# Routed low-rank AdaLN feed-forward with masked columns by Winograd block products

A Trainium2 kernel in raw Bass, and a series of changes to it. Each change is traced through the code, then its result is given.

The kernel treats 2048 tokens as `NPAIR` = 8 pairs of 128-row tiles and multiplies each pair by a folded weight with seven Winograd block products, adding low-rank and bias terms. Each operand is split into a high and a low part: Activation copies the high part, the vector engine subtracts it, and the tensor engine runs three matmuls for each partial product in `three`. Even pairs use PSUM banks 0 to 3 and odd pairs banks 4 to 7, named `BANK_X`, `BANK_Y`, `BANK_V` and `BANK_W`. Activation copies partial sums from PSUM into `u`; the vector engine adds the rest, masks, and adds into the `nat` tiles that the sync queue loads and stores. Counting semaphores order everything, and the last pair has its own tail, in which the `BANK_Y` product is computed, added and stored by quarters, the second of them in bank 1.

## The inputs

The reference program's inputs, by name, type and shape:

~~~text
x: float32 [8, 256, 1024]
itok_B_0_7: int32 [8]
L0_cond_W: float32 [1024, 1024]
L0_cond_Wr: float32 [8, 1024]
L0_cond_A: float32 [8, 16, 1024]
L0_cond_B: float32 [8, 1024, 16]
L0_ffn_weight: float32 [1024, 1024]
L0_ffn_bias: float32 [1024]
L0_ffn_centroids: float32 [64, 1024]
L0_ffn_assignments: int32 [1024]
~~~

## The kernel

This version passes the check below. Parts that the changes do not touch are left out, as marked.

~~~python
from contextlib import ExitStack
import concourse.bass as bass
from concourse import mybir
ALU = mybir.AluOpType
ACT = mybir.ActivationFunctionType
AX_X = mybir.AxisListType.X
F32 = mybir.dt.float32
F32R = mybir.dt.float32r
BF16 = mybir.dt.bfloat16
I32 = mybir.dt.int32
U32 = mybir.dt.uint32
P = 128
HALF = 512
QUARTER = HALF // 2
LANG_BIAS = 5.0
SCALING = 2.0
THRESHOLD = 0.01
TEMPERATURE = 0.1
NB, S, D, O, FO = 8, 256, 1024, 1024, 1024
E, R, C = 8, 16, 64
ER = E * R
NT = NB * S // P
NPAIR = NT // 2
KD = D // P
KO = O // P
KG = KD + 1
KH = KD // 2
AW = ER + E
AWG = AW + C
A1 = (HALF - C) // 2
A2 = (HALF - A1) // 2
PIECES = 4
JP = KO // PIECES
R11, R21, R22, T1, T2, T3, T4 = range(7)
S1, S2, S3, S4 = range(4)
ROUTER_STEPS = 11
SOFT_STEPS = 7
WARM_UP = 24
BANK_G = [3, 2]
BANK_AW = [0, 4]
BANK_HGT = 6
BANK_X, BANK_Y, BANK_V, BANK_W = range(4)
def adaln_ffn_kernel(nc, x, xt, ids, w9, awt, v1, v2, bias, assign, out):
    x_t = x.rearrange("b s d -> (b s) d")
    out_t = out.rearrange("b s d -> (b s) d")
    with ExitStack() as ctx:
        def sb(name, shape, dt, stack=ctx):
            return stack.enter_context(nc.sbuf_tensor(name, shape, dt))
        def sb_split(name, shape, stack=ctx):
            with nc.sbuf_tensor(name + "_raw", shape, F32) as raw:
                pass
            return raw, sb(name + "_lo", shape, F32R, stack)
        def sem(name):
            return ctx.enter_context(nc.semaphore(name))
        ident = sb("ident", [P, P], F32)
        gb_hi = sb("gb_hi", [P, C], F32R)
        gb_lo = sb("gb_lo", [P, C], F32R)
        onehot_a = sb("onehot_a", [C, FO], BF16)
        iota8 = sb("iota8", [P, E], F32)
        pidx = sb("pidx", [P, 1], F32)
        lang_bias = sb("lang_bias", [P, NB, E], F32)
        ones_b = sb("ones_b", [P, P], BF16)
# ... lines 63 to 135 left out
        ps = ctx.enter_context(nc.psum_tensor("ps", [P, 8, HALF], F32))
        def ps_aw(n):
            at = BANK_AW[n % 2]
            return ps[:, at:at + 2, :]
# ... lines 140 to 223 left out
        def blocks_before(q):
            return q + 1 if q < KG else KG + 2 * (q - KG) + 2
        def chunk_number(n, c):
            return KG + 2 * n + c + 1
        @block.sync
        def _(sp):
            def flat(tile):
                return tile.rearrange("p k t -> p (k t)")
            def load_w(q):
                b = q % 2
                if q <= KG:
                    if q >= 2:
                        sp.wait_ge(w_split, q - 1)
                    sp.dma_start(flat(wraw[b][:]), w9[W9[q]]).then_inc(w_landed[b], 16)
                else:
                    sp.wait_ge(g_ready, blocks_before(q - 2))
                    sp.dma_start(flat(w_in_place[b][:]), w9[W9[q]]).then_inc(w_landed[b], 16)
            def load_xt(c, tile):
                sp.dma_start(flat(xt_raw[c][:]), xt[tile]).then_inc(xt_landed[c], 16)
            def load_v1(p):
                sp.dma_start(flat(vt1_raw[:, JP * p:JP * p + JP, :]), v1[p]).then_inc(v1_landed[p], 16)
            def load_v2(p):
                sp.dma_start(flat(vt2_raw[:, JP * p:JP * p + JP, :]), v2[p]).then_inc(v2_landed[p], 16)
            def load_nat(i, c):
                s = i % 2
                if i >= 2:
                    sp.wait_ge(out_stored[s][c], 16 * (i // 2))
                sp.dma_start(nat[s][c][:], x_t[(2 * i + c) * P:(2 * i + c + 1) * P, :]).then_inc(nat_landed[s][c], 16)
            def store(i, c):
                s = i % 2
                sp.wait_ge(result[c], i + 1)
                sp.dma_start(out_t[(2 * i + c) * P:(2 * i + c + 1) * P, :], nat[s][c][:]).then_inc(out_stored[s][c], 16)
            half = KO // 2 * P
            sp.dma_start(flat(wraw[0][:, 0:KO // 2, :]), w9[0, :, 0:half]).then_inc(b0_landed, 16)
            load_v1(0)
            sp.dma_start(flat(wraw[0][:, KO // 2:KO, :]), w9[0, :, half:2 * half]).then_inc(w_landed[0], 16)
            load_v1(1)
            load_v1(2)
# ... lines 262 to 271 left out
            load_v2(3)
            sp.dma_start(flat(awt_raw[:]), awt).then_inc(awt_landed, 16)
            load_w(7)
            sp.dma_start(ids_raw[:], ids.partition_broadcast(P)).then_inc(ids_landed, 16)
            sp.dma_start(as_raw[:], assign.partition_broadcast(C)).then_inc(assign_landed, 16)
            load_w(8)
            load_w(9)
# ... lines 279 to 281 left out
            for n in range(1, NPAIR):
                sp.wait_ge(aw_ready[0], n)
                load_xt(0, 2 * n)
                load_w(n + KG + 1)
                sp.wait_ge(aw_ready[1], n)
                load_xt(1, 2 * n + 1)
            sp.wait_ge(aw_ready[0], NPAIR)
            load_xt(0, 0)
            sp.wait_ge(aw_ready[1], NPAIR)
            load_xt(1, 1)
            sp.dma_start(bias_row[:], bias.partition_broadcast(P)).then_inc(bias_landed, 16)
            sp.wait_ge(g_ready, blocks_before(2 * KG - 1))
            for i in range(2):
                for c in range(2):
                    load_nat(i, c)
            for i in range(NPAIR):
                if i + 1 < NPAIR:
                    sp.wait_ge(s_made, i + 1)
                    sp.wait_ge(sa_split, i + 1)
                    load_xt(0, 2 * i + 2)
                    sp.wait_ge(s22_split, i + 1)
                    load_xt(1, 2 * i + 3)
                if i >= 1:
                    store(i - 1, 0)
                    store(i - 1, 1)
                    if i + 1 < NPAIR:
                        load_nat(i + 1, 0)
                        load_nat(i + 1, 1)
            i = NPAIR - 1
            store(i, 1)
            parts = [slice(HALF, FO), slice(0, QUARTER), slice(QUARTER, HALF)]
            for n, cols in enumerate(parts):
                sp.wait_ge(result[0], i + 2 + n)
                sp.dma_start(out_t[2 * i * P:(2 * i + 1) * P, cols],
                             nat[i % 2][0][:, cols]).then_inc(out_stored[i % 2][0], 16)
            for s in range(2):
                for c in range(2):
                    sp.wait_ge(out_stored[s][c], 16 * (NPAIR // 2 + (2 if s == i % 2 and c == 0 else 0)))
        @block.gpsimd
        def _(pool):
            nc.gpsimd.memset(ident[:], 0.0).then_inc(const_ready, 1)
            pool.wait_ge(const_ready, 1)
            nc.gpsimd.affine_select(out=ident[:], in_=ident[:], compare_op=ALU.not_equal, fill=1.0, base=0,
                                    pattern=[[-1, P]], channel_multiplier=1).then_inc(const_ready, 1)
            nc.gpsimd.iota(iota8[:], [[1, E]], base=0, channel_multiplier=0,
                           allow_small_or_imprecise_dtypes=True).then_inc(const_ready, 1)
            nc.gpsimd.iota(pidx[:], [[0, 1]], base=0, channel_multiplier=1,
                           allow_small_or_imprecise_dtypes=True).then_inc(const_ready, 1)
            nc.gpsimd.memset(ones_b[:], 1.0).then_inc(const_ready, 1)
        def raw_of(kb, cols):
            at = slice(R11, T3 + 1, T3) if kb % 2 == 0 else slice(R21, R22 + 1)
            return gop_raw[:, at, kb // 2, cols]
        def chunk_cols(c):
            return slice(A1 + c * A2, A1 + (c + 1) * A2)
        @block.scalar
        def _(act):
            def copy(dst, src):
                return nc.scalar.activation(dst, src, ACT.Copy)
            def split_w(q):
                b = q % 2
                if q >= 2:
                    act.wait_ge(g_ready, blocks_before(q - 2))
                act.wait_ge(w_landed[b], 16 * (q // 2 + 1))
                copy(w_hi[b][:], (wraw if q <= KG else w_in_place)[b][:]).then_inc(w_hi_done, 1)
            def split_v1(p):
                act.wait_ge(v1_landed[p], 16)
                j = slice(JP * p, JP * p + JP)
                copy(vt1_hi[:, j, :], vt1_raw[:, j, :]).then_inc(v1_hi, 1)
            def split_v2(p):
                act.wait_ge(v2_landed[p], 16)
                j = slice(JP * p, JP * p + JP)
                copy(vt2_hi[:, j, :], vt2_raw[:, j, :]).then_inc(v2_hi, 1)
            def r_part(jj, cols, number):
                act.wait_ge(g_evicted, number)
                copy(gop_hi_r[:, :, jj, cols], gop_raw[:, 0:3, jj, cols]).then_inc(r_hi, 1)
            def t_part(jj):
                act.wait_ge(t_made, KH + jj + 1)
                copy(gop_hi_t[:, :, jj, :], gop_raw[:, T1:T4 + 1, jj, :]).then_inc(t_hi, 1)
            h = KO // 2
            act.wait_ge(b0_landed, 16)
# ... lines 362 to 369 left out
            def split_x(c, n):
                act.wait_ge(xt_landed[c], 16 * (n + 1))
                if n == 0:
                    act.wait_ge(w_split, KG + c)
                else:
                    act.wait_ge(aw_ready[c], n)
                copy(xt_hi[c][:], xt_raw[c][:]).then_inc(xt_hi_done[c], 1)
            for m in range(KG):
# ... lines 378 to 385 left out
                copy(gb3_raw[:, 0:2, 0:A1] if m == 0 else raw_of(m - 1, slice(0, A1)), halves)
                copy(gb_hi[:] if m == 0 else aw_hi[:, m - 1, AW:AWG], src[:, 2 * A1:HALF]).then_inc(g_evicted, 1)
                if 2 <= m < 2 + PIECES:
                    split_v2(m - 2)
# ... lines 390 to 396 left out
            def evict(n, c):
                act.wait_ge(g_ready, chunk_number(n, c))
                halves = ps[:, BANK_G[c], 0:2 * A2].rearrange("p (h f) -> p h f", h=2)
                copy(raw_of(n, chunk_cols(c)) if n < KD else gb3_raw[:, 0:2, chunk_cols(c)],
                     halves).then_inc(g_evicted, 1)
            def router_exp(n):
                act.wait_ge(router, ROUTER_STEPS * n + 4)
                nc.scalar.activation(e2[:], diff[:], ACT.Exp).then_inc(e2_ready, 1)
            def keep_hgt(n):
                act.wait_ge(hgt_ready, n + 1)
                if n == 0:
                    act.wait_ge(setup_step, 7)
                copy(hgt_all[:, 2 * n * P:(2 * n + 2) * P], ps_hgt).then_inc(hgt_stored, 1)
                if n >= 1:
                    act.wait_ge(logits_ready, n)
                copy(hgt_hi[:], ps_hgt).then_inc(hgt_hi_done, 1)
            def softmax_exp(n):
                act.wait_ge(soft, SOFT_STEPS * n + 2)
                if n >= 1:
                    act.wait_ge(soft, SOFT_STEPS * (n - 1) + 5)
                for c in range(2):
                    nc.scalar.activation(ex[:, c, :], ps_aw(n)[:, c, AW:AWG], ACT.Exp, bias=negb[:, c:c + 1],
                                         scale=1.0 / TEMPERATURE, accum_out=esum[:, c:c + 1]).then_inc(exp_done, 1)
            for n in range(NPAIR):
# ... lines 421 to 433 left out
                if n >= 1:
                    softmax_exp(n - 1)
            def keep(dst, bank, i, free, kept):
                if i >= 1:
                    act.wait_ge(free, i)
                copy(u[:, dst, :], ps[:, 4 * (i % 2) + bank, :]).then_inc(kept, 1)
            def hi_a(i):
                act.wait_ge(xt_landed[0], 16 * (NPAIR + i + 1))
                if i == 0:
                    act.wait_ge(g_ready, blocks_before(2 * KG - 2))
                else:
                    act.wait_ge(l1_used, i)
                copy(sl_a_hi[:], xt_raw[0][:]).then_inc(sa_hi, 1)
            def hi_22(i):
                act.wait_ge(xt_landed[1], 16 * (NPAIR + i + 1))
                if i == 0:
                    act.wait_ge(g_ready, blocks_before(2 * KG - 1))
                else:
                    act.wait_ge(l22_used, i)
                copy(sl_22_hi[:], xt_raw[1][:, 1::2, :]).then_inc(s22_hi, 1)
            def hi_s(i):
                act.wait_ge(s_made, i + 1)
                if i == 0:
                    act.wait_ge(g_ready, blocks_before(2 * KG - 1))
                else:
                    act.wait_ge(w_bank, 2 * i)
                copy(sl_s_hi[:], s_raw[:]).then_inc(ss_hi, 1)
            def hi_hgm(i):
                if i == 0:
                    act.wait_ge(aw_ready[1], NPAIR)
                if i >= 2:
                    act.wait_ge(w_bank, 2 * (i - 1))
                copy(hgm_hi[i % 2][:], hgt_all[:, 2 * i * P:(2 * i + 2) * P]).then_inc(hgm_hi_done, 1)
            hi_a(0)
            r_part(KH - 1, slice(A1, HALF), chunk_number(KD - 1, 1))
# ... lines 469 to 475 left out
            for i in range(NPAIR):
                hi_s(i)
                act.wait_ge(x_bank, 3 * i + 1)
                keep(0, BANK_X, i, result[0], p1_kept)
                if i == 0:
# ... lines 481 to 501 left out
        def _(dve):
            def rest(dst, src, hi):
                return nc.vector.tensor_tensor(dst, src, hi.bitcast(F32), ALU.subtract)
            def minus(dst, a, b):
                return nc.vector.tensor_tensor(dst, a, b, ALU.subtract)
            def split_w(q):
                b = q % 2
                dve.wait_ge(w_hi_done, q + 1)
                rest(w_lo[b][:], (wraw if q <= KG else w_in_place)[b][:], w_hi[b][:]).then_inc(w_split, 1)
            def split_v1(p):
                dve.wait_ge(v1_hi, p + 1)
                j = slice(JP * p, JP * p + JP)
                rest(vt1_lo[:, j, :], vt1_raw[:, j, :], vt1_hi[:, j, :]).then_inc(v1_split, 1)
            def split_v2(p):
                dve.wait_ge(v2_hi, p + 1)
                j = slice(JP * p, JP * p + JP)
                rest(vt2_lo[:, j, :], vt2_raw[:, j, :], vt2_hi[:, j, :]).then_inc(v2_split, 1)
            def t_sums(k, jj, cols, number):
                g = gop_raw[:, :, jj, cols]
                dve.wait_ge(g_evicted, number)
                minus(g[:, T1, :], g[:, T3, :], g[:, R11, :]).then_inc(t_step, 1)
                dve.wait_ge(t_step, 3 * k + 1)
                minus(g[:, T3, :], g[:, R22, :], g[:, T3, :]).then_inc(t_step, 1)
                minus(g[:, T2, :], g[:, R22, :], g[:, T1, :]).then_inc(t_step, 1)
                dve.wait_ge(t_step, 3 * k + 3)
                minus(g[:, T4, :], g[:, T2, :], g[:, R21, :]).then_inc(t_made, 1)
            def r_rest(k, jj, cols):
                dve.wait_ge(t_made, k + 1)
                dve.wait_ge(r_hi, k + 1)
                rest(gop_lo[:, 0:3, jj, cols], gop_raw[:, 0:3, jj, cols], gop_hi_r[:, :, jj, cols]).then_inc(gop_split, 1)
            def t_rest(jj):
                dve.wait_ge(t_hi, jj + 1)
                rest(gop_lo[:, T1:T4 + 1, jj, :], gop_raw[:, T1:T4 + 1, jj, :], gop_hi_t[:, :, jj, :]).then_inc(gop_split, 1)
# ... lines 535 to 544 left out
            def split_x(c, n):
                dve.wait_ge(xt_hi_done[c], n + 1)
                rest(xt_lo[c][:], xt_raw[c][:], xt_hi[c][:]).then_inc(xt_split[c], 1)
# ... lines 548 to 587 left out
            def route(n):
# ... lines 589 to 600 left out
                for c in range(2):
                    nc.vector.max_index(idx8[:, c, :], m8[:, c, :], rl[:, c, :]).then_inc(router, 1)
                dve.wait_ge(router, base + 6)
                nc.vector.tensor_tensor(pick[:], iota8[:].unsqueeze(1).unsqueeze(1).broadcast_to([P, 2, 2, E]),
                                        idx8[:, :, 0:2].unsqueeze(3).broadcast_to([P, 2, 2, E]),
                                        ALU.is_equal).then_inc(router, 1)
                dve.wait_ge(e2_ready, n + 1)
                nc.vector.tensor_scalar(den[:], e2[:], 1.0, 1.0 / SCALING, ALU.add, ALU.mult).then_inc(router, 1)
                dve.wait_ge(router, base + 8)
                nc.vector.reciprocal(wts[:, :, 0], den[:]).then_inc(router, 1)
                dve.wait_ge(router, base + 9)
                nc.vector.tensor_tensor(wts[:, :, 1], wts[:, :, 0], e2[:], ALU.mult).then_inc(router, 1)
                dve.wait_ge(router, base + 10)
                nc.vector.tensor_tensor(pick[:], pick[:], wts[:].unsqueeze(3).broadcast_to([P, 2, 2, E]),
                                        ALU.mult).then_inc(router, 1)
                dve.wait_ge(router, base + 11)
                nc.vector.tensor_tensor(gates[:], pick[:, :, 0, :], pick[:, :, 1, :],
                                        ALU.add).then_inc(gates_ready, 1)
                dve.wait_ge(gates_ready, n + 1)
                nc.vector.tensor_tensor(hg[:].rearrange("p c (e r) -> p c e r", r=R),
                                        aw[:, :, 0:ER].rearrange("p c (e r) -> p c e r", r=R),
                                        gates[:].unsqueeze(3).broadcast_to([P, 2, E, R]),
                                        ALU.mult).then_inc(hg_ready, 1)
            def split_hgt(n):
                dve.wait_ge(hgt_hi_done, n + 1)
                rest(hgt_lo[:], hgt_all[:, 2 * n * P:(2 * n + 2) * P], hgt_hi[:]).then_inc(hgt_split, 1)
            def softmax_max(n):
                base = SOFT_STEPS * n
                dve.wait_ge(logits_ready, n + 1)
                nc.vector.tensor_reduce(mx[:], ps_aw(n)[:, :, AW:AWG], AX_X, ALU.max).then_inc(soft, 1)
                dve.wait_ge(soft, base + 1)
                nc.vector.tensor_scalar(negb[:], mx[:], -1.0 / TEMPERATURE, None, ALU.mult).then_inc(soft, 1)
            def softmax_hits(n):
                base = SOFT_STEPS * n
                dve.wait_ge(exp_done, 2 * n + 2)
                nc.vector.reciprocal(rsum[:], esum[:]).then_inc(soft, 1)
                dve.wait_ge(soft, base + 3)
                for c in range(2):
                    nc.vector.tensor_scalar(hits[:, c, :], ex[:, c, :], rsum[:, c:c + 1], THRESHOLD,
                                            ALU.mult, ALU.is_gt).then_inc(soft, 1)
                dve.wait_ge(soft, base + 5)
                nc.vector.tensor_reduce(qsel[:, 2 * n:2 * n + 2], hits[:], AX_X, ALU.max).then_inc(soft, 1)
                nc.vector.tensor_tensor(hit_sum[:], hit_sum[:], hits[:], ALU.add).then_inc(soft, 1)
            for n in range(1, NPAIR):
                split_x(0, n)
# ... lines 646 to 657 left out
            def s_sums(i):
                for c in range(2):
                    dve.wait_ge(xt_landed[c], 16 * (NPAIR + i + 1))
                if i >= 1:
                    dve.wait_ge(ss_split, i)
                else:
                    for c in range(2):
                        dve.wait_ge(aw_ready[c], NPAIR)
                l11, l12 = xt_raw[0][:, 0::2, :], xt_raw[0][:, 1::2, :]
                l21, l22 = xt_raw[1][:, 0::2, :], xt_raw[1][:, 1::2, :]
                nc.vector.tensor_tensor(s_raw[:, S1], l21, l22, ALU.add).then_inc(s_step, 1)
                minus(s_raw[:, S3], l11, l21).then_inc(s_step, 1)
                dve.wait_ge(s_step, 3 * i + 1)
                minus(s_raw[:, S2], s_raw[:, S1], l11).then_inc(s_step, 1)
                dve.wait_ge(s_step, 3 * i + 3)
                minus(s_raw[:, S4], l12, s_raw[:, S2]).then_inc(s_made, 1)
            def rest_a(i):
                dve.wait_ge(sa_hi, i + 1)
                rest(sl_a_lo[:], xt_raw[0][:], sl_a_hi[:]).then_inc(sa_split, 1)
            def rest_22(i):
                dve.wait_ge(s22_hi, i + 1)
                rest(sl_22_lo[:], xt_raw[1][:, 1::2, :], sl_22_hi[:]).then_inc(s22_split, 1)
            def rest_s(i):
                dve.wait_ge(ss_hi, i + 1)
                rest(sl_s_lo[:], s_raw[:], sl_s_hi[:]).then_inc(ss_split, 1)
            def rest_hgm(i):
                dve.wait_ge(hgm_hi_done, i + 1)
                rest(hgm_lo[i % 2][:], hgt_all[:, 2 * i * P:(2 * i + 2) * P], hgm_hi[i % 2][:]).then_inc(hgm_split, 1)
            t_sums(2 * KH - 1, KH - 1, slice(A1, HALF), chunk_number(KD - 1, 1))
            r_rest(2 * KH - 1, KH - 1, slice(A1, HALF))
# ... lines 688 to 697 left out
            dve.wait_ge(gb3_hi_done, 1)
            rest(gb3_lo[:], gb3_raw[:], gb3_hi[:]).then_inc(gb3_split, 1)
            def bank(i, b):
                return ps[:, 4 * (i % 2) + b, :]
            def add11(i):
                dve.wait_ge(y_bank, i + 1)
                dve.wait_ge(p1_kept, i + 1)
                nc.vector.tensor_tensor(u[:, 0, :], bank(i, BANK_Y), u[:, 0, :], ALU.add).then_inc(sum11, 1)
            def add12(i):
                dve.wait_ge(w_bank, 2 * i + 2)
                dve.wait_ge(u2_kept, i + 1)
                nc.vector.tensor_tensor(u[:, 1, :], bank(i, BANK_W), u[:, 1, :], ALU.add).then_inc(sum12, 1)
            def add22(i):
                dve.wait_ge(p5_kept, i + 1)
                dve.wait_ge(u3_kept, i + 1)
                nc.vector.tensor_tensor(u[:, 3, :], bank(i, BANK_X), u[:, 3, :], ALU.add).then_inc(sum22, 1)
            def add21(i):
                dve.wait_ge(v_bank, i + 1)
                dve.wait_ge(u3_kept, i + 1)
                minus(u[:, 2, :], u[:, 2, :], bank(i, BANK_V)).then_inc(sum21, 1)
            def base(i, c, cols=slice(0, FO)):
                at = nat[i % 2][c][:, cols]
                dve.wait_ge(nat_landed[i % 2][c], 16 * (i // 2 + 1))
                nc.vector.scalar_tensor_tensor(out=at, in0=bias_row[:, cols], scalar=qsel[:, 2 * i + c:2 * i + c + 1],
                                               in1=at, op0=ALU.mult, op1=ALU.add).then_inc(based[c], 1)
            def mask(i, c):
                w = u[:, 2 * c:2 * c + 2, :].rearrange("p h f -> p (h f)")
                first, second = (sum11, sum12) if c == 0 else (sum21, sum22)
                dve.wait_ge(first, i + 1)
                dve.wait_ge(second, i + 1)
                nc.vector.scalar_tensor_tensor(out=w, in0=w, scalar=qsel[:, 2 * i + c:2 * i + c + 1], in1=mask_row[:],
                                               op0=ALU.mult, op1=ALU.mult).then_inc(masked[c], 1)
            def finish(i, c):
                w = u[:, 2 * c:2 * c + 2, :].rearrange("p h f -> p (h f)")
                at = nat[i % 2][c][:]
                dve.wait_ge(masked[c], i + 1)
                dve.wait_ge(based[c], i + 1)
                nc.vector.tensor_tensor(at, w, at, ALU.add).then_inc(result[c], 1)
            softmax_max(NPAIR - 1)
            s_sums(1)
            add11(0)
            softmax_hits(NPAIR - 1)
            dve.wait_ge(soft, SOFT_STEPS * NPAIR)
            nc.vector.tensor_copy(hit_b[:], hit_sum[:]).then_inc(hit_ready, 1)
            rest_a(1)
            rest_22(1)
            rest_hgm(1)
            add22(0)
            add21(0)
            dve.wait_ge(count_ready, 1)
            nc.vector.tensor_scalar(csel[:], ps[0:C, 7, 0:P], 0.0, None, ALU.is_gt).then_inc(csel_ready, 1)
            add12(0)
            dve.wait_ge(mask_done, 1)
            dve.wait_ge(bias_landed, 16)
            nc.vector.tensor_tensor(bias_row[:], bias_row[:], mask_row[:], ALU.mult).then_inc(bias_masked, 1)
            dve.wait_ge(bias_masked, 1)
            for i in range(1, NPAIR):
                if i == 1:
                    base(0, 0)
                    mask(0, 0)
                    finish(0, 0)
                    rest_s(1)
                    base(0, 1)
                    mask(0, 1)
                    finish(0, 1)
                elif i == NPAIR - 1:
                    add22(i - 1)
                    add21(i - 1)
                    base(i - 1, 0)
                    add12(i - 1)
                    mask(i - 1, 0)
                    finish(i - 1, 0)
                    rest_s(i)
                    base(i - 1, 1)
                    mask(i - 1, 1)
                    finish(i - 1, 1)
                else:
                    add22(i - 1)
                    add21(i - 1)
                    base(i - 1, 1)
                    mask(i - 1, 1)
                    add12(i - 1)
                    base(i - 1, 0)
                    mask(i - 1, 0)
                    finish(i - 1, 1)
                    finish(i - 1, 0)
                    rest_s(i)
                if i + 1 < NPAIR:
                    s_sums(i + 1)
                    add11(i)
                    rest_a(i + 1)
                    rest_22(i + 1)
                    rest_hgm(i + 1)
            i = NPAIR - 1
            f1, f2 = slice(0, HALF), slice(HALF, FO)
            at = nat[i % 2][0]
            q0 = qsel[:, 2 * i:2 * i + 1]
            def masked_to(dst, src, cols):
                return nc.vector.scalar_tensor_tensor(out=dst, in0=src, scalar=q0, in1=mask_row[:, cols],
                                                      op0=ALU.mult, op1=ALU.mult)
            base(i, 0)
            dve.wait_ge(p1_kept, i + 1)
            masked_to(u[:, 0, :], u[:, 0, :], f1).then_inc(masked[0], 1)
            base(i, 1)
            dve.wait_ge(masked[0], i + 1)
            dve.wait_ge(based[0], i + 1)
            nc.vector.tensor_tensor(at[:, f1], u[:, 0, :], at[:, f1], ALU.add).then_inc(result[0], 1)
            add22(i)
            add21(i)
            mask(i, 1)
            finish(i, 1)
            add12(i)
            dve.wait_ge(sum12, i + 1)
            masked_to(u[:, 1, :], u[:, 1, :], f2).then_inc(masked[0], 1)
            dve.wait_ge(masked[0], i + 2)
            nc.vector.tensor_tensor(at[:, f2], u[:, 1, :], at[:, f2], ALU.add).then_inc(result[0], 1)
            dve.wait_ge(result[0], i + 1)
            for h in range(2):
                cols = slice(h * QUARTER, (h + 1) * QUARTER)
                dve.wait_ge(y_bank, i + 1 + h)
                masked_to(u[:, 0, cols], bank(i + h, BANK_Y)[:, cols], cols).then_inc(masked[0], 1)
                dve.wait_ge(masked[0], i + 3 + h)
                nc.vector.tensor_tensor(at[:, cols], u[:, 0, cols], at[:, cols], ALU.add).then_inc(result[0], 1)
        @block.tensor
        def _(pe):
            def three(dst, l_hi, l_lo, r_hi, r_lo, start, stop):
                nc.tensor.matmul(dst, l_hi, r_hi, start=start, stop=False, skip_group_check=True)
                nc.tensor.matmul(dst, l_hi, r_lo, start=False, stop=False, skip_group_check=True)
                return nc.tensor.matmul(dst, l_lo, r_hi, start=False, stop=stop, skip_group_check=True)
            pe.wait_ge(const_ready, 2)
            for _ in range(WARM_UP):
                nc.tensor.transpose(ps[:, 0, 0:P], ident[:], ident[:])
            for m in range(KG):
                b = m % 2
                dst = ps[:, BANK_G[(m + 1) % 2], :]
                if m >= 2:
                    pe.wait_ge(cent_split, m - 1)
                if m >= 1:
                    pe.wait_ge(w_split, m + 1)
                for j in range(KO):
                    if m == 0:
                        if j == 0:
                            pe.wait_ge(b0_split, 1)
                        if j == KO // 2:
                            pe.wait_ge(w_split, 1)
                        if j % JP == 0:
                            pe.wait_ge(v1_split, j // JP + 1)
# ... lines 845 to 862 left out
            def token_product(c, n):
                pe.wait_ge(xt_split[c], n + 1)
                if n == 0:
                    pe.wait_ge(awt_split, 1)
                    pe.wait_ge(cent_split, KG)
                if n >= 2:
                    pe.wait_ge(exp_done, 2 * n - 2)
                for k in range(KD):
                    last = three(ps_aw(n)[:, c, 0:AWG], xt_hi[c][:, k, :], xt_lo[c][:, k, :], aw_hi[:, k, :],
                                 aw_lo[:, k, :], k == 0, k == KD - 1)
                last.then_inc(aw_ready[c], 1)
            def turn_hg(n):
                pe.wait_ge(hg_ready, n + 1)
                if n >= 1:
                    pe.wait_ge(hgt_hi_done, n)
                for c in range(2):
                    last = nc.tensor.transpose(ps_hgt[:, c * P:(c + 1) * P], hg[:, c, :], ident[:])
                last.then_inc(hgt_ready, 1)
            def lora_logits(n):
                pe.wait_ge(hgt_split, n + 1)
                for c in range(2):
                    t = slice(c * P, (c + 1) * P)
                    last = three(ps_aw(n)[:, c, AW:AWG], hgt_hi[:, t], hgt_lo[:, t], gb_hi[:], gb_lo[:], False, True)
                last.then_inc(logits_ready, 1)
# ... lines 887 to 898 left out
            def right(op):
                return (gop_hi_r, op) if op <= R22 else (gop_hi_t, op - T1)
            def product(i, bank, left, op, start, stop=True):
                hi, at = right(op)
                dst = ps[:, 4 * (i % 2) + bank, :]
                for k in range(KH):
                    l_hi, l_lo = left(k)
                    last = three(dst, l_hi, l_lo, hi[:, at, k, :], gop_lo[:, op, k, :], start and k == 0,
                                 stop and k == KH - 1)
                return last
            def lora(i, bank, c, half):
                t = slice(c * P, (c + 1) * P)
                return three(ps[:, 4 * (i % 2) + bank, :], hgm_hi[i % 2][:, t], hgm_lo[i % 2][:, t],
                             gb3_hi[:, half, :], gb3_lo[:, half, :], False, True)
            def l11(k):
                return sl_a_hi[:, 2 * k, :], sl_a_lo[:, 2 * k, :]
            def l12(k):
                return sl_a_hi[:, 2 * k + 1, :], sl_a_lo[:, 2 * k + 1, :]
            def l22(k):
                return sl_22_hi[:, k, :], sl_22_lo[:, k, :]
            def s_of(s):
                return lambda k: (sl_s_hi[:, s, k, :], sl_s_lo[:, s, k, :])
            def hit_counts():
                pe.wait_ge(hit_ready, 1)
                for c in range(2):
                    last = nc.tensor.matmul(ps[0:C, 7, 0:P], hit_b[:, c, :], ones_b[:], start=(c == 0), stop=(c == 1))
                last.then_inc(count_ready, 1)
            def column_mask():
                pe.wait_ge(csel_ready, 1)
                for c in range(2):
                    last = nc.tensor.matmul(ps[:, 6 + c, :], csel[:], onehot_a[:, c * HALF:(c + 1) * HALF],
                                            start=True, stop=True)
                last.then_inc(mask_ready, 1)
            def lora11(i):
                pe.wait_ge(hgm_split, i + 1)
                lora(i, BANK_Y, 0, 0).then_inc(y_bank, 1)
            def lora21(i):
                lora(i, BANK_V, 1, 2).then_inc(v_bank, 1)
            for i in range(NPAIR - 1):
                pe.wait_ge(sa_split, i + 1)
                if i == 0:
                    pe.wait_ge(gop_split, 3 * KH - 1)
                if i == 1:
                    pe.wait_ge(exp_done, 2 * NPAIR)
                if i >= 2:
                    pe.wait_ge(sum22, i - 1)
                product(i, BANK_X, l11, R11, True).then_inc(x_bank, 1)
                if i >= 2:
                    pe.wait_ge(sum11, i - 1)
                product(i, BANK_Y, l12, R21, True, False).then_inc(l1_used, 1)
                if i >= 1:
                    lora11(i)
                pe.wait_ge(s22_split, i + 1)
                if i == 0:
                    pe.wait_ge(gop_split, 3 * KH)
                if i == 1:
                    pe.wait_ge(mask_done, 1)
                if i >= 2:
                    pe.wait_ge(sum21, i - 1)
                product(i, BANK_V, l22, T4, True, False).then_inc(l22_used, 1)
                if i >= 1:
                    lora21(i)
                if i == 0:
                    lora_logits(NPAIR - 1)
                pe.wait_ge(ss_split, i + 1)
                pe.wait_ge(p1_kept, i + 1)
                product(i, BANK_X, s_of(S2), T2, False).then_inc(x_bank, 1)
                if i >= 2:
                    pe.wait_ge(sum12, i - 1)
                product(i, BANK_W, s_of(S1), T1, True).then_inc(w_bank, 1)
                if i == 0:
                    pe.wait_ge(gb3_split, 1)
                    lora11(0)
                    lora21(0)
                pe.wait_ge(u2_kept, i + 1)
                product(i, BANK_X, s_of(S3), T3, False, False)
                lora(i, BANK_X, 1, 1).then_inc(x_bank, 1)
                if i == 0:
                    hit_counts()
                pe.wait_ge(p5_kept, i + 1)
                product(i, BANK_W, s_of(S4), R22, False, False)
                lora(i, BANK_W, 0, 1).then_inc(w_bank, 1)
                if i == 0:
                    column_mask()
            i = NPAIR - 1
            pe.wait_ge(sa_split, i + 1)
            pe.wait_ge(sum22, i - 1)
            product(i, BANK_X, l11, R11, True).then_inc(x_bank, 1)
            pe.wait_ge(s22_split, i + 1)
            pe.wait_ge(sum21, i - 1)
            product(i, BANK_V, l22, T4, True, False)
            pe.wait_ge(hgm_split, i + 1)
            lora21(i)
            pe.wait_ge(ss_split, i + 1)
            pe.wait_ge(p1_kept, i + 1)
            product(i, BANK_X, s_of(S2), T2, False).then_inc(x_bank, 1)
            pe.wait_ge(sum12, i - 1)
            product(i, BANK_W, s_of(S1), T1, True).then_inc(w_bank, 1)
            pe.wait_ge(u2_kept, i + 1)
            product(i, BANK_X, s_of(S3), T3, False, False)
            lora(i, BANK_X, 1, 1).then_inc(x_bank, 1)
            pe.wait_ge(p5_kept, i + 1)
            product(i, BANK_W, s_of(S4), R22, False, False)
            lora(i, BANK_W, 0, 1).then_inc(w_bank, 1)
            for h in range(2):
                cols = slice(h * QUARTER, (h + 1) * QUARTER)
                dst = ps[:, 4 * ((i + h) % 2) + BANK_Y, cols]
                pe.wait_ge(sum11, i - 1 + h)
                for k in range(KH):
                    l_hi, l_lo = l12(k)
                    three(dst, l_hi, l_lo, gop_hi_r[:, R21, k, cols], gop_lo[:, R21, k, cols], k == 0, False)
                t = slice(0, P)
                three(dst, hgm_hi[i % 2][:, t], hgm_lo[i % 2][:, t], gb3_hi[:, 0, cols], gb3_lo[:, 0, cols], False,
                      True).then_inc(y_bank, 1)
_INS = ["x", "xt", "itok_B_0_7", "w9", "awt", "v1", "v2", "L0_ffn_bias", "L0_ffn_assignments"]
def laid_out(x, A, Wr, W, B, V, cent):
    import numpy as np
    xt = x.reshape(NT, P, KD, P).transpose(0, 3, 2, 1).reshape(NT, P, KD * P)
    w = W.reshape(KO, P, KD, P).transpose(2, 1, 0, 3).reshape(KD, P, KO * P)
    b = B.transpose(1, 0, 2).reshape(KO, P, ER).transpose(1, 0, 2).reshape(1, P, KO * P)
    awt = np.concatenate([A.reshape(ER, D), Wr], 0).reshape(AW, KD, P).transpose(2, 1, 0).reshape(P, KD * AW)
    def turned(v):
        v = v.reshape(v.shape[0], PIECES, JP, P).transpose(1, 3, 2, 0)
        return v.reshape(PIECES, P, -1)
    def both(lo, hi):
        return [V[lo:hi], V[HALF + lo:HALF + hi]]
    v1 = turned(np.concatenate(both(0, A1) + [cent], 0))
    v2 = turned(np.concatenate(both(A1, A1 + A2) + both(A1 + A2, HALF), 0))
    return {"xt": xt, "w9": np.concatenate([b, w], 0), "awt": awt, "v1": v1, "v2": v2}
def kernel(**inputs):
    import numpy as np
    import concourse.bacc as bacc
    from concourse.bass_utils import run_bass_kernel_spmd
    nc = bacc.Bacc("TRN2", target_bir_lowering=False, num_devices=1, dynamic_dma_scratch_size=1024)
    given = {k: np.asarray(v) for k, v in inputs.items()}
    given |= laid_out(given["x"], given["L0_cond_A"], given["L0_cond_Wr"], given["L0_cond_W"], given["L0_cond_B"],
                      given["L0_ffn_weight"], given["L0_ffn_centroids"])
    arrays, args = {}, []
    for name in _INS:
        a = np.ascontiguousarray(given[name])
        arrays[f"in_{name}"] = a
        args.append(nc.dram_tensor(f"in_{name}", a.shape, mybir.dt.from_np(a.dtype), kind="ExternalInput").ap())
    shape = given["x"].shape
    out = nc.dram_tensor("out_0", shape, F32, kind="ExternalOutput").ap()
# ... lines 1043 to 1046 left out
~~~

## The check

Each version is built for the chip and then run in the instruction-level simulator with its race detector on. The run must end, and the outputs must be finite and agree with the reference within bounds. A version can fail by a data race (a PSUM bank conflict among them), a semaphore race, a deadlock, NaN or inf, wrong values, a read of memory that it has not written, or a refusal by the build. The simulator fills memory that was never written with NaN and refuses most reads of bytes that still belong to an earlier tile.

## Change 1, to the kernel above

~~~diff
--- before.py
+++ after.py
@@ -760,17 +760,6 @@
                     base(0, 1)
                     mask(0, 1)
                     finish(0, 1)
-                elif i == NPAIR - 1:
-                    add22(i - 1)
-                    add21(i - 1)
-                    base(i - 1, 0)
-                    add12(i - 1)
-                    mask(i - 1, 0)
-                    finish(i - 1, 0)
-                    rest_s(i)
-                    base(i - 1, 1)
-                    mask(i - 1, 1)
-                    finish(i - 1, 1)
                 else:
                     add22(i - 1)
                     add21(i - 1)
~~~

The change removes the vector branch for `i == NPAIR - 1`, so the last iteration takes the general order, with both `finish` calls after both `mask` calls and before `rest_s(i)`. Two things are to be checked: whether every wait met in that order is fed by work that does not itself wait on later vector steps, and whether `mask(i - 1, 0)` still follows `sum11` and `sum12` of its pair.

With `NPAIR` 8, iteration 7 of the vector loop now runs `add22(6)`, `add21(6)`, `base(6, 1)`, `mask(6, 1)`, `add12(6)`, `base(6, 0)`, `mask(6, 0)`, `finish(6, 1)`, `finish(6, 0)`, `rest_s(7)`. The adds wait on `v_bank` 7, `w_bank` 14 and pair 6's kept copies. The tensor engine's pair 6 asks the vector engine for `sa_split`, `hgm_split`, `s22_split` and `ss_split` 7 and for sums at 5, all given by iteration 6. `keep` for pair 6 waits on a result count of 6, given by the `finish` calls for pair 5 in iteration 6. `rest_s(7)` needs `hi_s(7)`, which waits on `s_made` 8, from `s_sums(7)` in iteration 6, and on `w_bank` 14. No wait points forward.

`add11(6)` ran in iteration 6 and brought `sum11` to 7. `add12(6)` stands ahead of `mask(6, 0)` and brings `sum12` to 7. `mask` waits on both, and `finish(6, 0)` waits on `masked[0]` 7 and `based[0]` 7. The stores wait on `result[0]` and `result[1]` separately, so the order of the two `finish` calls does not matter to them.

Verdict: it passes the check.

Result: the version passed the check.

## Change 2, on top of change 1

~~~diff
--- before.py
+++ after.py
@@ -923,7 +923,7 @@
                 lora(i, BANK_Y, 0, 0).then_inc(y_bank, 1)
             def lora21(i):
                 lora(i, BANK_V, 1, 2).then_inc(v_bank, 1)
-            for i in range(NPAIR - 1):
+            for i in range(NPAIR):
                 pe.wait_ge(sa_split, i + 1)
                 if i == 0:
                     pe.wait_ge(gop_split, 3 * KH - 1)
~~~

The change extends the tensor engine's main loop to all `NPAIR` pairs and keeps the separate code for pair `NPAIR - 1` after it. Two things are to be checked: whether the tail's wait on `sum22` keeps its first `BANK_X` product behind every read of that bank, and whether each `y_bank` value the vector tail awaits implies that the quarter it reads is written.

For pair 7, `BANK_X` is bank 4. The loop now gives it pair 7's three products, with `x_bank` going to 22, 23 and 24; `p1_kept` 8 precedes the second and `u2_kept` 8 the third. The finished sum then has two readers: the Activation copy under `u3_kept`, which `add21` takes from `u[:, 2, :]`, and the vector engine's `add22(7)`.

No printed tensor line waits on `u3_kept`. After `p5_kept` 8 the loop ends with the `BANK_W` product, and the tail waits on `sa_split` 8, already reached, and on `sum22` at `i - 1` = 6, which `add22(5)` gave. Then `product(i, BANK_X, l11, R11, True)` writes bank 4 again while Activation's copy is unordered against it. The Trainium skill's PSUM page calls two engines on one bank and quadrant a collision. This is met first.

The loop also brings `y_bank` to 8. The tail's first quarter, in bank 5, makes it 9, and that is the value at which the vector tail reads columns 256:512 of bank 1. That quarter is written only at 10, so the second place fails too.

Verdict: it fails with a data race.

Result: the version failed with a data race.

~~~text
PsumBankConflict: PSUM bank conflict (core 0): Activation READ(ps) and the earlier PE WRITE(ps) both use PSUM bank 4, partitions 0-31, and nothing orders them: the earlier instruction is PE instruction #1896 and engine Activation is only synchronized with PE instructions through #1877. Two engines may not access one 2048-byte PSUM bank within the same 32-partition quadrant at the same time, reads included and whether or not their bytes overlap (here partitions 0-127 on PE and 0-127 on Activation): the bank is one single-ported RAM per partition and the hardware does not arbitrate. On trn2 the NEFF runs to completion and NRT reports TRAINIUM_NC_ERROR_TYPE_PSUM_COLLISION (NRT_EXEC_COMPLETED_WITH_ERR, code 1004), a colliding read can return corrupted data and a colliding Activation or DVE write is mostly dropped; measured for every pairing of a PE write, an Activation read or write and a DVE read or write in one block, clean across quadrants and across banks. Order the two with a semaphore wait, or put them on different banks. (neuron-cc's scheduler fences such pairs, in a pass concourse does not run; Tile serializes the accesses to each PSUM bank.)
[cut]
~~~

## Change 3, to the kernel above

~~~diff
--- before.py
+++ after.py
@@ -309,14 +309,14 @@
                         load_nat(i + 1, 1)
             i = NPAIR - 1
             store(i, 1)
-            parts = [slice(HALF, FO), slice(0, QUARTER), slice(QUARTER, HALF)]
-            for n, cols in enumerate(parts):
-                sp.wait_ge(result[0], i + 2 + n)
-                sp.dma_start(out_t[2 * i * P:(2 * i + 1) * P, cols],
-                             nat[i % 2][0][:, cols]).then_inc(out_stored[i % 2][0], 16)
+            sp.wait_ge(result[0], i + 1)
+            at = slice(2 * i * P, (2 * i + 1) * P)
+            sp.dma_start(out_t[at, 0:HALF], nat[i % 2][0][:, 0:HALF]).then_inc(out_stored[i % 2][0], 16)
+            sp.wait_ge(result[0], i + 2)
+            sp.dma_start(out_t[at, HALF:FO], nat[i % 2][0][:, HALF:FO]).then_inc(out_stored[i % 2][0], 16)
             for s in range(2):
                 for c in range(2):
-                    sp.wait_ge(out_stored[s][c], 16 * (NPAIR // 2 + (2 if s == i % 2 and c == 0 else 0)))
+                    sp.wait_ge(out_stored[s][c], 16 * (NPAIR // 2 + (s == i % 2 and c == 0)))
         @block.gpsimd
         def _(pool):
             nc.gpsimd.memset(ident[:], 0.0).then_inc(const_ready, 1)
~~~

The change replaces the three final stores of the last pair's first tile by two half-row stores, after `result[0]` reaches `i + 1` and `i + 2`, and lowers the final `out_stored` count. Two things are to be checked: whether columns `0:HALF` of `nat` hold their final values once `result[0]` reaches `i + 1`, and whether the closing `out_stored` waits cover every store issued.

In the vector tail `i` is 7, and `result[0]` stands at 7 after pair 6. The first tail add, of the masked copy kept in `u[:, 0, :]`, touches `at[:, f1]`, columns 0:512, and makes it 8. The add on `at[:, f2]` makes it 9. The loop over `h` then adds the `BANK_Y` product to columns 0:256, making 10, and to columns 256:512, making 11.

The new store of columns `0:HALF` waits on `result[0]` 8, where the `BANK_Y` term is still missing. Its DMA reads `nat[1][0]` and raises `out_stored[1][0]` from 48 to 64 when it completes. The quarter adds write the same columns after waiting on `y_bank` and `masked[0]`; nothing in the vector code waits on that store. The last `out_stored[1][0]` count behind this buffer's reuse is the 48 awaited in `load_nat(7, 0)`. The write for `h` 0 therefore races with the DMA's read.

The closing wait is 16 * (4 + 1) = 80, equal to three whole stores and two halves, so that place holds. The stored half would also lack its `BANK_Y` term.

Verdict: it fails with a data race.

Result: the version failed with a data race.

~~~text
RaceCondition: Single-core race (core 0)
WRITE(nat10) without proper synchronization with prior op READ(nat10) that updates out_stored10 to 64, but this WRITE only waited on out_stored10 >= 48. The prior op is SDMA packets on HWDGE queue of SP (qSPDynamicHW) engines 0,1,2,3,4,5,6,7,8,9,10,11,12,13,14,15 (#94 on engine 0).
Prior Instruction I-228 :  SP DMACopy wait:S[result0]>=8 out=[dt.float32@out_0_set+1835008:[[1024, 128], [1, 512]]] in=[dt.float32@nat10_set:[[1024, 128], [1, 512]]] queue=qSPDynamicHW mode=Copy oob_is_err=True cce_op=AluOpType.bypass single_packet=False ant_dge_precooked=True  update:S[out_stored10]+=16
[cut]
~~~
